# A change to a kernel

A Trainium2 kernel in raw Bass. Each change is traced through the code before it is run; then its result is given, and at the end why.

## The inputs

From the reference program:

~~~python
kernel_name = 'mk_cond_seq_d2_seqx_r2_e0bc66'
~~~

The reference program's inputs, by name, type and shape:

~~~text
x: float32 [2, 2048, 512]
cond_1024: float32 [2, 512]
L0_cond_W_ada: float32 [512, 3072]
L0_cond_b_ada: float32 [3072]
L0_cond_scale1: float32 [512]
L0_cond_W_qkv: float32 [512, 1536]
L0_cond_b_qkv: float32 [1536]
L0_cond_W_out: float32 [512, 512]
L0_cond_b_out: float32 [512]
L0_cond_scale2: float32 [512]
L0_cond_W_ff1: float32 [512, 2048]
L0_cond_b_ff1: float32 [2048]
L0_cond_W_ff2: float32 [2048, 512]
L0_cond_b_ff2: float32 [512]
L1_cond_ln_g: float32 [512]
L1_cond_ln_b: float32 [512]
L1_cond_Wg: float32 [512, 512]
L1_cond_bg: float32 [512]
L1_cond_Wb: float32 [512, 512]
L1_cond_bb: float32 [512]
L1_cond_Wqkv: float32 [1536, 512]
L1_cond_bqkv: float32 [1536]
L1_cond_Wp: float32 [512, 512]
L1_cond_bp: float32 [512]
L1_cond_W1: float32 [2048, 512]
L1_cond_b1: float32 [2048]
L1_cond_W2: float32 [512, 2048]
L1_cond_b2: float32 [512]
~~~

## The kernel

This version passes the check below. Parts that the changes do not touch are left out, as marked.

~~~python
from contextlib import ExitStack
import concourse.bass as bass
from concourse import mybir
F32 = mybir.dt.float32
F32R = mybir.dt.float32r
ALU = mybir.AluOpType
ACT = mybir.ActivationFunctionType
AX = mybir.AxisListType
ds = bass.ds
P = 128
D = 512
C = D // P
EPS = 1e-5
SCALE0, SHIFT0, SCALE1, SHIFT1, SCALE2, SHIFT2, GATE0, GBIAS0, GATE1, GBIAS1 = range(10)
MODS = 10
COLS = 6
def wait(eng, sem, value):
    if not isinstance(value, int) or value > 0:
        eng.wait_ge(sem, value)
def live(index, count):
    return not isinstance(index, int) or 0 <= index < count
def back(j, u, lag):
    t = u - lag
    return 2 * j + t, t % 2, j + t // 2
def pipeline(eng, steps, head, tail, step):
    for s in range(head):
        step(*divmod(s, 2))
    with eng.Fori(head // 2, (steps - tail) // 2) as j:
        for u in range(2):
            step(j, u)
    for s in range(steps - tail, steps):
        step(*divmod(s, 2))
def triple(pe, out, lhs, rhs, start, stop):
    pe.matmul(out, lhs[1], rhs[0], start=start, stop=False)
    pe.matmul(out, lhs[0], rhs[1], start=False, stop=False)
    return pe.matmul(out, lhs[0], rhs[0], start=False, stop=stop)
class Memory:
    def __init__(self, nc, stack, phase):
        self.nc, self.stack, self.phase = nc, stack, phase
        self.sems = []
    def sb(self, name, shape, dt=F32):
        return self.stack.enter_context(self.nc.sbuf_tensor(f"{self.phase}_{name}", shape, dt))
    def ps(self, name, shape, dt=F32):
        return self.stack.enter_context(self.nc.psum_tensor(f"{self.phase}_{name}", shape, dt))
    def sem(self, name):
        self.sems.append(self.stack.enter_context(self.nc.semaphore(f"{self.phase}_{name}")))
        return self.sems[-1]
    def clear(self):
        with self.nc.Block() as block:
            @block.gpsimd
            def _(pool):
                for sem in self.sems:
                    pool.sem_clear(sem)
class Weights:
    def __init__(self, mem, chunks):
        self.chunks = chunks
        self.stage = [mem.sb(f"wstage{n}", [P, 2048]) for n in range(2)]
        self.loaded = [mem.sem(f"w_loaded{n}") for n in range(2)]
        self.hi_done = mem.sem("w_hi_done")
        self.lo_done = mem.sem("w_lo_done")
    def staged(self, n):
        a = self.chunks[n][0].shape[1]
        return self.stage[n % 2][:].rearrange("p (a b) -> p a b", a=a)
    def load(self, sp):
        for n, (source, _, _) in enumerate(self.chunks):
            wait(sp, self.lo_done, n - 1)
            sp.dma_start(self.staged(n), source).then_inc(self.loaded[n % 2], 16)
    def round_hi(self, act):
        for n, (_, hi, _) in enumerate(self.chunks):
            act.wait_ge(self.loaded[n % 2], 16 * (n // 2 + 1))
            act.activation(hi, self.staged(n), ACT.Copy).then_inc(self.hi_done, 1)
    def rest_lo(self, dve):
        for n, (_, hi, lo) in enumerate(self.chunks):
            dve.wait_ge(self.hi_done, n + 1)
            dve.tensor_tensor(lo, self.staged(n), hi.bitcast(F32), ALU.subtract).then_inc(self.lo_done, 1)
    def wait_split(self, pe):
        pe.wait_ge(self.lo_done, len(self.chunks))
def modulation(nc, dram, mods, ident, cols):
    with ExitStack() as stack:
        m = Memory(nc, stack, "mod")
        B = 2
        VEC = ["scale1", "scale2", "b_out", "b_ff2", "ln_g", "ln_b"]
# ... lines 83 to 103 left out
        MADE = [SCALE0, SCALE1, SCALE2, SHIFT2, GBIAS0, GBIAS1]
        RAW = {SHIFT0: 0, GATE0: 2, SHIFT1: 3, GATE1: 5}
# ... lines 106 to 135 left out
        def _(act):
            act.wait_ge(cond_done, 1)
            act.activation(sig[:], cond[:], ACT.Exp, scale=-1.0).then_inc(exp_done, 1)
# ... lines 139 to 183 left out
def column(cols, row, b, c):
    return cols[:, ds(b * (COLS * C) + (row * C + c), 1)]
def window_attention(nc, dram, x, x1, mods, ident, cols, T):
    N = T // P
    WPB = N // 2
    H, DH = 8, 64
    with ExitStack() as stack:
# ... lines 191 to 243 left out
        STEPS, HEAD, TAIL = N + 4, 4, 4
        def score(h):
            return ps_s[:, h % 2, (h // 2) * P:(h // 2 + 1) * P]
# ... lines 247 to 277 left out
            def step(j, u):
                w, p, _ = back(j, u, 0)
                if live(w, N):
                    wait(pool, sq_done, w + 1)
                    pool.tensor_tensor(var[:, p:p + 1], ss[:, p:p + 1], eps[:], ALU.add).then_inc(var_done, 1)
                    wait(pool, var_done, w + 1)
                    pool.tensor_tensor(rstd[:, p:p + 1], var[:, p:p + 1], half[:], ALU.pow).then_inc(rstd_done, 1)
                w, p, k = back(j, u, 3)
                if live(w, N):
                    wait(pool, xres_loaded[p], 16 * (k + 1))
                    pool.tensor_tensor(xres[:, p], xres[:, p], gbias[:, ds(w // WPB, 1), :].rearrange("p a d -> p (a d)"),
                                       ALU.add).then_inc(xres_done, 1)
# ... lines 290 to 399 left out
            def project(w, p, n):
                for c in range(C):
                    mm = triple(pe, ps_mm[:, n % 2, :], (hh[:, p, c, :], hl[:, p, c, :]),
                                [x_[:, c, n * D:(n + 1) * D] for x_ in wqkv], c == 0, c == C - 1)
                mm.then_inc(qkv_mm, 1)
# ... lines 405 to 467 left out
def feed_forward(nc, dram, x1, x2, mods, ident, cols, T):
    NB = T // D
    BPB = NB // 2
    F = 4 * D
    J = F // P
    K = 4
    with ExitStack() as stack:
# ... lines 475 to 488 left out
            def _(dve):
                weights.rest_lo(dve)
                weights.wait_split(dve)
# ... lines 492 to 521 left out
        STEPS, HEAD, TAIL = NB + 1, 2, 1
        TURN = {3 * k + 3: k for k in range(K)}
# ... lines 524 to 531 left out
                def load_res(k):
                    wait(sp, x2_done, K * b1 + k - 1)
                    sp.dma_start(xres[:, k % 2], x1[ds((b1 * K + k) * P, P), :]).then_inc(xres_loaded[k % 2], 16)
                def store(k):
                    wait(sp, x2_done, K * b1 + k + 1)
                    sp.dma_start(x2[ds((b1 * K + k) * P, P), :], xo[:, k % 2]).then_inc(stored[k % 2], 16)
# ... lines 538 to 578 left out
        def _(act):
            def step(j, u):
                b0, _, _ = back(j, u, 0)
                b1, _, _ = back(j, u, 1)
                for c_ in range(J):
                    if live(b1, NB):
                        wait(act, f1_mm, J * b1 + c_ + 1)
                        wait(act, gl_done, J * b1 + c_ - 1)
                        act.activation(g[:, c_ % 2], ps_f[:, c_ % 2, :], ACT.Gelu_apprx_tanh,
                                       bias=cols[:, 48 + c_:49 + c_]).then_inc(gelu_done, 1)
                    if live(b0, NB) and c_ % 3 == 1 and c_ // 3 < K:
                        k = c_ // 3
                        wait(act, x_loaded[k % 2], 16 * (2 * b0 + k // 2 + 1))
                        act.activation(sq[:], xw[:, k % 2], ACT.Square, scale=D ** -0.5, accum_out=ss[:, k % 2:k % 2 + 1]).then_inc(sq_done, 1)
                    if live(b0, NB) and c_ in TURN:
                        k = TURN[c_]
                        wait(act, xt_mm, K * b0 + k + 1)
# ... lines 596 to 602 left out
        def _(dve):
            dve.wait_ge(const_loaded, 64)
            def step(j, u):
                b0, q0, _ = back(j, u, 0)
                b1, _, _ = back(j, u, 1)
                for c_ in range(J):
                    p = c_ % 2
                    if live(b0, NB) and c_ % 3 == 2 and c_ // 3 < K:
                        k = c_ // 3
                        wait(dve, rstd_done, K * b0 + k + 1)
                        wait(dve, xt_mm, K * b0 + k - 1)
                        dve.tensor_scalar(xn[:, k % 2], xw[:, k % 2], rstd[:, k % 2:k % 2 + 1], None, ALU.mult).then_inc(xn_done, 1)
                    if live(b1, NB):
# ... lines 616 to 619 left out
                        dve.tensor_tensor(gl[:, p], g[:, p], gh[:, p].bitcast(F32), ALU.subtract).then_inc(gl_done, 1)
                    if live(b0, NB) and c_ in TURN:
                        k = TURN[c_]
                        at = slice(k * P, (k + 1) * P)
# ... lines 624 to 641 left out
        def _(pe):
            def step(j, u):
                b0, _, _ = back(j, u, 0)
                b1, q1, _ = back(j, u, 1)
                for c_ in range(J + 1):
                    if c_ < J and live(b1, NB):
                        if c_ == 0:
                            wait(pe, hl_done, K * b1 + K)
# ... lines 650 to 653 left out
                        mm.then_inc(f1_mm, 1)
                    if live(b0, NB) and c_ in TURN:
                        k = TURN[c_]
                        wait(pe, xn_done, K * b0 + k + 1)
# ... lines 658 to 660 left out
                        mm.then_inc(xt_mm, 1)
                    if c_ > 0 and live(b1, NB):
                        f = c_ - 1
                        wait(pe, gl_done, J * b1 + f + 1)
# ... lines 665 to 671 left out
def project_qkv(nc, dram, x2, q_hl, k_hl, v_d, ident, cols, T):
    NB = T // D
    BPB = NB // 2
    K = 4
    G = 2 * C
    with ExitStack() as stack:
# ... lines 678 to 706 left out
        STEPS, HEAD, TAIL = NB + 1, 2, 1
        M = G + K
        TURN = {2 + 3 * k: k for k in range(K)}
        @block.sync
        def _(sp):
            weights.load(sp)
            sp.dma_start(bv[:], dram["b_v1"].partition_broadcast(P)).then_inc(const_loaded, 16)
            def step(j, u):
                b0, _, _ = back(j, u, 0)
                b1, _, _ = back(j, u, 1)
                def load(k):
                    wait(sp, xn_done, K * b0 + k - 1)
                    sp.dma_start(xw[:, k % 2], x2[ds((b0 * K + k) * P, P), :]).then_inc(x_loaded[k % 2], 16)
                for k in range(2):
                    if live(b0, NB):
                        load(k)
                for n in range(M):
                    if live(b1, NB):
                        if n < G:
                            to, c = (q_hl, n) if n < C else (k_hl, n - C)
                            wait(sp, fl_done, G * b1 + n + 1)
                            sp.dma_start(to[0, ds(b1 // BPB * D + c * P, P), ds(b1 % BPB * D, D)], fh[:, n % 2].bitcast(F32)).then_inc(f_stored[n % 2], 16)
                            sp.dma_start(to[1, ds(b1 // BPB * D + c * P, P), ds(b1 % BPB * D, D)], fl[:, n % 2].bitcast(F32)).then_inc(f_stored[n % 2], 16)
                        else:
                            k = n - G
                            wait(sp, v_done, K * b1 + k + 1)
                            sp.dma_start(v_d[ds(b1 // BPB * D, D), ds(b1 % BPB * D + k * P, P)].rearrange("(g t) f -> t g f", t=P),
                                         vo[:, k % 2].rearrange("t (g f) -> t g f", g=C)).then_inc(v_stored[k % 2], 16)
                    if live(b0, NB) and n in (2, 5):
                        load(2 if n == 2 else 3)
            pipeline(sp, STEPS, HEAD, TAIL, step)
            for p in range(2):
                sp.wait_ge(f_stored[p], 32 * (G // 2) * NB)
                sp.wait_ge(v_stored[p], 16 * (K // 2) * NB)
        @block.gpsimd
        def _(pool):
            pool.memset(half[:], -0.5).then_inc(pow_set, 1)
            pool.memset(eps[:], EPS).then_inc(pow_set, 1)
            pool.wait_ge(pow_set, 2)
            def step(j, u):
                b0, _, _ = back(j, u, 0)
                for k in range(K):
                    p = k % 2
                    if live(b0, NB):
                        wait(pool, mv_done, K * b0 + k + 1)
                        pool.tensor_tensor(var[:, p:p + 1], mv[:, p, 1:2], eps[:], ALU.add).then_inc(var_done, 1)
                        wait(pool, var_done, K * b0 + k + 1)
                        pool.tensor_tensor(rstd[:, p:p + 1], var[:, p:p + 1], half[:], ALU.pow).then_inc(rstd_done, 1)
            pipeline(pool, STEPS, HEAD, TAIL, step)
        @block.scalar
        def _(act):
            weights.round_hi(act)
            def step(j, u):
                b0, _, _ = back(j, u, 0)
                b1, _, _ = back(j, u, 1)
                for n in range(M):
                    if live(b1, NB) and n < G:
                        wait(act, p_mm, M * b1 + n + 1)
                        wait(act, fl_done, G * b1 + n - 1)
                        act.activation(f[:, n % 2], ps_p[:, n % 4, :], ACT.Identity, bias=cols[:, 64 + n:65 + n]).then_inc(f_done, 1)
                    if live(b0, NB) and n in TURN:
                        k = TURN[n]
                        wait(act, xt_mm, K * b0 + k + 1)
                        wait(act, hl_done, K * b0 + k - 1)
                        for c in range(C):
                            a = act.activation(hf[:, k % 2, c], ps_x[:, k % 2, c * P:(c + 1) * P], ACT.Identity,
                                               scale=column(cols, SCALE2, b0 // BPB, c), bias=column(cols, SHIFT2, b0 // BPB, c))
                        a.then_inc(affine_done, 1)
            pipeline(act, STEPS, HEAD, TAIL, step)
        @block.vector
        def _(dve):
            weights.rest_lo(dve)
            dve.wait_ge(const_loaded, 16)
            def step(j, u):
                b0, q0, _ = back(j, u, 0)
                b1, _, _ = back(j, u, 1)
                def stats(k):
                    p = k % 2
                    wait(dve, x_loaded[p], 16 * (2 * b0 + k // 2 + 1))
                    dve.bn_stats(st[:, p], xw[:, p]).then_inc(stat_done, 1)
                    wait(dve, stat_done, K * b0 + k + 1)
                    wait(dve, rstd_done, K * b0 + k - 1)
                def aggregate(k):
                    p = k % 2
                    dve.bn_aggr(mv[:, p], st[:, p]).then_inc(mv_done, 1)
                def normalise(k):
                    p = k % 2
                    wait(dve, mv_done, K * b0 + k + 1)
                    wait(dve, rstd_done, K * b0 + k + 1)
                    wait(dve, xt_mm, K * b0 + k - 1)
                    dve.tensor_scalar(xn[:, p], xw[:, p], mv[:, p, 0:1], rstd[:, p:p + 1], ALU.subtract, ALU.mult).then_inc(xn_done, 1)
                for n in range(M):
                    if live(b0, NB) and n % 3 == 0:
                        stats(n // 3)
                    if live(b0, NB) and n % 3 == 1:
                        normalise(n // 3)
                    if live(b1, NB) and n < G:
                        p = n % 2
                        wait(dve, f_done, G * b1 + n + 1)
                        wait(dve, f_stored[p], 32 * ((G // 2) * b1 + n // 2))
                        dve.tensor_copy(fh[:, p], f[:, p]).then_inc(fh_done, 1)
                        wait(dve, fh_done, G * b1 + n + 1)
                        dve.tensor_tensor(fl[:, p], f[:, p], fh[:, p].bitcast(F32), ALU.subtract).then_inc(fl_done, 1)
                    if live(b1, NB) and n >= G:
                        k = n - G
                        wait(dve, p_mm, M * b1 + n + 1)
                        wait(dve, v_stored[k % 2], 16 * (2 * b1 + k // 2))
                        dve.tensor_tensor(vo[:, k % 2], ps_p[:, n % 4, :], bv[:], ALU.add).then_inc(v_done, 1)
                    if live(b0, NB) and n % 3 == 0:
                        aggregate(n // 3)
                    if live(b0, NB) and n in TURN:
                        k = TURN[n]
                        at = slice(k * P, (k + 1) * P)
                        wait(dve, affine_done, K * b0 + k + 1)
                        wait(dve, p_mm, M * (b0 - 1))
                        dve.tensor_copy(hh[:, q0, :, at], hf[:, k % 2]).then_inc(hh_done, 1)
                        wait(dve, hh_done, K * b0 + k + 1)
                        dve.tensor_tensor(hl[:, q0, :, at], hf[:, k % 2], hh[:, q0, :, at].bitcast(F32),
                                          ALU.subtract).then_inc(hl_done, 1)
            pipeline(dve, STEPS, HEAD, TAIL, step)
        @block.tensor
        def _(pe):
            weights.wait_split(pe)
            def step(j, u):
                b0, _, _ = back(j, u, 0)
                b1, q1, _ = back(j, u, 1)
                for n in range(M):
                    if live(b1, NB):
                        if n == 0:
                            wait(pe, hl_done, K * b1 + K)
                        if n < 4:
                            wait(pe, v_done, K * (b1 - 1) + n + 1)
                        else:
                            wait(pe, f_done, G * b1 + n - 3)
                        for c in range(C):
                            if n < G:
                                mm = triple(pe, ps_p[:, n % 4, :], [x_[:, c, n * P:(n + 1) * P] for x_ in w],
                                            (hh[:, q1, c, :], hl[:, q1, c, :]), c == 0, c == C - 1)
                            else:
                                at = slice((n - G) * P, (n - G + 1) * P)
                                mm = triple(pe, ps_p[:, n % 4, :], (hh[:, q1, c, at], hl[:, q1, c, at]),
                                            [x_[:, c, 2 * D:3 * D] for x_ in w], c == 0, c == C - 1)
                        mm.then_inc(p_mm, 1)
                    if live(b0, NB) and n in TURN:
                        k = TURN[n]
                        wait(pe, xn_done, K * b0 + k + 1)
                        wait(pe, affine_done, K * b0 + k - 1)
                        for c in range(C):
                            mm = pe.transpose(ps_x[:, k % 2, c * P:(c + 1) * P], xn[:, k % 2, c * P:(c + 1) * P], ident[:])
                        mm.then_inc(xt_mm, 1)
            pipeline(pe, STEPS, HEAD, TAIL, step)
def full_attention(nc, ident_src, q_hl, k_hl, v_d, o_t, T):
    HG, HD = 4, 32
    S = T // 2
    KT = S // P
    QB = S // D
    ITEMS = 2 * C * QB
    U = KT * HG
    RING = 4
    BANKS = 3
    EARLY = {14: 4, 15: 3}
    AHEAD = [5, 4, 4, 3, 2, 4, 6, 4, 4, 6, 4, 5, 6, 0, 0, 0]
    SPLIT = 5
    TURN = 13
    first_block = sum(EARLY.values())
    AHEAD_AT = [first_block + sum(AHEAD[:k]) for k in range(KT + 1)]
    EARLY_AT = {k: sum(EARLY[i] for i in EARLY if i < k) for k in EARLY}
    assert AHEAD_AT[KT] == U
    PE_SUMS = (5, 8, 11, 13, 15)
    POOL_SUMS = [k for k in range(KT) if k not in PE_SUMS]
    POOL_OPS = len(POOL_SUMS) - 1
    pool_after = {k: max(n, 1) for n, k in enumerate(POOL_SUMS)}
    LOOP = 8
    def count(item, per_item, done):
        return per_item * item + (done + per_item)
    with ExitStack() as stack:
        m = Memory(nc, stack, "att")
        kst = [m.sb(f"kst{n}", [98, HG, S], F32R) for n in range(2)]
        qst = [m.sb(f"qst{n}", [98, HG, D], F32R) for n in range(4)]
        vt = [m.sb(f"vt{n}", [P, KT, HG * HD]) for n in range(2)]
        prob = m.sb("prob", [P, RING, HG, D])
        acc = m.sb("acc", [P, 2, HG, D])
        scale = m.sb("scale", [P, HD])
        mx = m.sb("mx", [P, U])
        m16 = m.sb("m16", [P, 16])
        ident = m.sb("ident", [P, P])
        nmh = m.sb("nmh", [16, 2, P], F32R)
        nml = m.sb("nml", [16, 2, P], F32R)
        oraw = m.sb("oraw", [P, D])
        rec = m.sb("rec", [P, D])
        on = m.sb("on", [P, D])
        ps_st = m.ps("ps_st", [P, BANKS, D])
        ps_mx = m.ps("ps_mx", [P, BANKS, D])
        ps_o = m.ps("ps_o", [P, D])
        ps_sum = m.ps("ps_sum", [P, D])
        s = m.sem
        const_done, ident_loaded, o_stored = s("const_done"), s("ident_loaded"), s("o_stored")
        q_loaded = [s(f"q_loaded{n}") for n in range(4)]
        k_loaded, v_loaded, negmax_loaded = ([s(f"{x}{n}") for n in range(2)] for x in ("k_loaded", "v_loaded", "negmax_loaded"))
        ahead_mm, max_done, allmax_done, allmax_mm, negmax_done = (s(n) for n in (
            "ahead_mm", "max_done", "allmax_done", "allmax_mm", "negmax_done"))
        half_max = s("half_max")
        score_mm, exp_done, pv_mm, pool_done, sum_mm, rec_done, oraw_done, on_done = (s(n) for n in (
            "score_mm", "exp_done", "pv_mm", "pool_done", "sum_mm", "rec_done", "oraw_done", "on_done"))
        block = stack.enter_context(nc.Block())
        def drive(eng, ahead, tile, flush):
            ahead()
            for kt in range(SPLIT):
                tile(0, 0, kt)
            with eng.Fori(0, ITEMS // LOOP - 1) as j:
                for r in range(LOOP):
                    for kt in range(SPLIT, KT):
                        tile(j, r, kt)
                    for kt in range(SPLIT):
                        tile(j, r + 1, kt)
            j = ITEMS // LOOP - 1
            for r in range(LOOP):
                for kt in range(SPLIT, KT):
                    tile(j, r, kt)
                if r + 1 < LOOP:
                    for kt in range(SPLIT):
                        tile(j, r + 1, kt)
            flush()
        @block.sync
        def _(sp):
            def load_q(j, r):
                n = 2 * j + r // QB
                for row, part in ((0, 0), (1, 1), (2, 0)):
                    sp.dma_start(qst[r % 4][HD * row:HD * row + HD].bitcast(F32),
                                 q_hl[part, ds(n * P, P), r % QB * D:(r % QB + 1) * D].rearrange(
                                     "(h d) t -> d h t", d=HD)).then_inc(q_loaded[r % 4], 16)
            def load_kv(j, r):
                n = 2 * j + r // QB
                p = (r // QB) % 2
                for row, part in ((0, 0), (1, 0), (2, 1)):
                    sp.dma_start(kst[p][HD * row:HD * row + HD].bitcast(F32),
                                 k_hl[part, ds(n * P, P), :].rearrange(
                                     "(h d) t -> d h t", d=HD)).then_inc(k_loaded[p], 16)
                sp.dma_start(vt[p][:].rearrange("p k f -> p (k f)"), v_d[ds(n * P, P), :]).then_inc(v_loaded[p], 16)
            def load_negmax(j, r):
                wait(sp, negmax_done, count(LOOP * j + r, 1, 1))
                for row, t in ((96, nmh), (97, nml)):
                    sp.dma_start(qst[r % 4][row:row + 1].bitcast(F32).rearrange("o h (t q) -> o (h t) q", q=P),
                                 t[:, r % 2, :].bitcast(F32)).then_inc(negmax_loaded[r % 2], 16)
            def store(j, r):
                item = LOOP * j + r
                n = 2 * j + r // QB
                wait(sp, on_done, count(item, 1, 1))
                sp.dma_start(o_t[ds(n * P, P), r % QB * D:(r % QB + 1) * D], on[:]).then_inc(o_stored, 16)
            def ahead():
                sp.dma_start(ident[:], ident_src).then_inc(ident_loaded, 16)
                load_q(0, 0)
                load_kv(0, 0)
                load_q(0, 1)
                load_negmax(0, 0)
            def tile(j, r, kt):
                item = LOOP * j + r
                if kt == 3 and not (isinstance(item, int) and item == 0):
                    store(j, r - 1)
                if kt == 4:
                    wait(sp, score_mm, count(item, U, 0))
                    wait(sp, pv_mm, count(item, KT, 0))
                    if r % QB == 0 and live(item + QB, ITEMS):
                        load_kv(j, r + QB)
                    if live(item + 2, ITEMS):
                        load_q(j, r + 2)
                if kt == TURN and live(item + 1, ITEMS):
                    load_negmax(j, r + 1)
            def flush():
                store(ITEMS // LOOP - 1, LOOP - 1)
                sp.wait_ge(o_stored, 16 * ITEMS)
            drive(sp, ahead, tile, flush)
        @block.gpsimd
        def _(pool):
            pool.sem_inc(pool_done, POOL_OPS)
            pool.memset(scale[:], float(D) ** 0.5).then_inc(const_done, 1)
            for n in range(2):
                pool.wait_ge(const_done, n + 1)
                pool.memset(kst[n][96:98].bitcast(F32), 1.0).then_inc(const_done, 1)
            def tile(j, r, kt):
                item = LOOP * j + r
                if kt in POOL_SUMS and kt != POOL_SUMS[0]:
                    wait(pool, exp_done, count(item, U, HG * (kt + 1)))
                    a = acc[:, r % 2]
                    if kt == POOL_SUMS[1]:
                        wait(pool, sum_mm, count(item - 2, 1, 1))
                        first = prob[:, POOL_SUMS[0] % RING]
                    else:
                        wait(pool, pool_done, count(item, POOL_OPS, pool_after[kt] - 1))
                        first = a
                    pool.tensor_tensor(a, first, prob[:, kt % RING], ALU.add).then_inc(pool_done, 1)
            drive(pool, lambda: None, tile, lambda: None)
        @block.scalar
        def _(act):
            act.sem_inc(exp_done, U)
            act.sem_inc(oraw_done, 1)
            def copy_out(j, r):
                item = LOOP * j + r
                wait(act, pv_mm, count(item, KT, KT))
                wait(act, on_done, count(item - 1, 1, 1))
                act.activation(oraw[:], ps_o[:], ACT.Copy).then_inc(oraw_done, 1)
            def tile(j, r, kt):
                item = LOOP * j + r
                for h in range(HG):
                    wait(act, score_mm, count(item, U, HG * kt + h + 1))
                    if h == 0:
                        wait(act, pv_mm, count(item, KT, kt - RING + 1))
                        old = (kt - RING) % KT
                        if old in POOL_SUMS:
                            of = item if kt >= RING else item - 1
                            wait(act, pool_done, count(of, POOL_OPS, pool_after[old]))
                    act.activation(prob[:, kt % RING, h], ps_st[:, (HG * kt + h) % BANKS, :], ACT.Exp).then_inc(exp_done, 1)
                    if kt == 0 and h == 3 and not (isinstance(item, int) and item == 0):
                        copy_out(j, r - 1)
            drive(act, lambda: None, tile, lambda: copy_out(ITEMS // LOOP - 1, LOOP - 1))
        @block.vector
        def _(dve):
            for sem, n in ((max_done, U), (allmax_done, 1), (negmax_done, 1), (rec_done, 2), (on_done, 1)):
                dve.sem_inc(sem, n)
            def reduce_blocks(j, r, a, b):
                item = LOOP * j + r
                for n in range(a, b):
                    wait(dve, ahead_mm, count(item, U, n + 1))
                    if n == 0:
                        wait(dve, allmax_done, count(item, 1, 0))
                    dve.tensor_reduce(mx[:, n:n + 1], ps_mx[:, n % BANKS, :], AX.X, ALU.max).then_inc(max_done, 1)
                    if n == U - 1:
                        wait(dve, max_done, count(item, U, U))
                        wait(dve, allmax_mm, item)
                        dve.tensor_reduce(m16[:], mx[:].rearrange("p (b k) -> p b k", b=16), AX.X, ALU.max,
                                          negate=True).then_inc(allmax_done, 1)
            def split_max(j, r):
                item = LOOP * j + r
                wait(dve, allmax_mm, item + 1)
                wait(dve, negmax_loaded[r % 2], 32 * (4 * j + r // 2))
                dve.tensor_copy(nmh[:, r % 2], ps_mx[0:16, 1, 0:P]).then_inc(half_max, 1)
                wait(dve, half_max, item + 1)
                dve.tensor_tensor(nml[:, r % 2], ps_mx[0:16, 1, 0:P], nmh[:, r % 2].bitcast(F32), ALU.subtract).then_inc(negmax_done, 1)
            def finish(j, r, part):
                item = LOOP * j + r
                at = slice(part * D // 2, (part + 1) * D // 2)
                if part == 0:
                    wait(dve, sum_mm, count(item, 1, 1))
                    wait(dve, on_done, count(item, 1, 0))
                dve.reciprocal(rec[:, at], ps_sum[:, at]).then_inc(rec_done, 1)
                if part == 1:
                    wait(dve, rec_done, count(item, 2, 2))
                    wait(dve, oraw_done, count(item, 1, 1))
                    wait(dve, o_stored, 16 * item)
                    dve.tensor_tensor(on[:], oraw[:], rec[:], ALU.mult).then_inc(on_done, 1)
            def ahead():
                reduce_blocks(0, 0, 0, U)
                split_max(0, 0)
                reduce_blocks(0, 1, 0, first_block)
            def tile(j, r, kt):
                item = LOOP * j + r
                if live(item + 1, ITEMS):
                    reduce_blocks(j, r + 1, AHEAD_AT[kt], AHEAD_AT[kt + 1])
                    if kt == TURN:
                        split_max(j, r + 1)
                if kt in EARLY and live(item + 2, ITEMS):
                    reduce_blocks(j, r + 2, EARLY_AT[kt], EARLY_AT[kt] + EARLY[kt])
                if kt in (3, 4) and not (isinstance(item, int) and item == 0):
                    finish(j, r - 1, kt - 3)
            def flush():
                for part in range(2):
                    finish(ITEMS // LOOP - 1, LOOP - 1, part)
            drive(dve, ahead, tile, flush)
        @block.tensor
        def _(pe):
            for sem, n in ((ahead_mm, U), (score_mm, U), (pv_mm, KT), (sum_mm, 1)):
                pe.sem_inc(sem, n)
            pe.wait_ge(const_done, 3)
            pe.wait_ge(ident_loaded, 16)
            def blocks(j, r, a, b):
                item = LOOP * j + r
                for n in range(a, b):
                    if n == 0:
                        wait(pe, q_loaded[r % 4], 48 * (2 * j + r // 4 + 1))
                        wait(pe, k_loaded[(r // QB) % 2], 48 * (j + r // (2 * QB) + 1))
                        wait(pe, max_done, count(item, U, 0))
                    elif n == 1:
                        wait(pe, negmax_done, count(item, 1, 0))
                    elif n >= BANKS:
                        wait(pe, max_done, count(item, U, n - BANKS + 1))
                    h, t, k = n // 16, (n // 4) % 4, n % 4
                    pe.matmul(ps_mx[:, n % BANKS, :], qst[r % 4][0:96, h, t * P:(t + 1) * P],
                              kst[(r // QB) % 2][0:96, h, k * D:(k + 1) * D], start=True, stop=True).then_inc(ahead_mm, 1)
            def turn_max(j, r):
                item = LOOP * j + r
                wait(pe, allmax_done, count(item, 1, 1))
                pe.transpose(ps_mx[0:16, 1, 0:P], m16[:], ident[:]).then_inc(allmax_mm, 1)
            def score(j, r, kt, h):
                item = LOOP * j + r
                n = HG * kt + h
                if n == 0:
                    wait(pe, negmax_loaded[r % 2], 32 * (4 * j + r // 2 + 1))
                    wait(pe, exp_done, count(item, U, 0))
                elif n >= BANKS:
                    wait(pe, exp_done, count(item, U, n - BANKS + 1))
                pe.matmul(ps_st[:, n % BANKS, :], kst[(r // QB) % 2][:, h, kt * P:(kt + 1) * P], qst[r % 4][:, h, :],
                          start=True, stop=True).then_inc(score_mm, 1)
            def add_sums(rhs, start, stop):
                for h in range(HG):
                    mm = pe.matmul(ps_sum[HD * h:HD * h + HD, :], scale[:], rhs[:, h, :], start=start, stop=stop,
                                   skip_group_check=True)
                return mm
            def values(j, r, kt):
                item = LOOP * j + r
                p = (r // QB) % 2
                wait(pe, exp_done, count(item, U, HG * (kt + 1)))
                if kt == 0:
                    wait(pe, oraw_done, count(item, 1, 0))
                    wait(pe, v_loaded[p], 16 * (j + r // (2 * QB) + 1))
                if kt in PE_SUMS:
                    if kt == PE_SUMS[0]:
                        wait(pe, rec_done, count(item, 2, 0))
                    add_sums(prob[:, kt % RING], kt == PE_SUMS[0], False)
                for h in range(HG):
                    mm = pe.matmul(ps_o[HD * h:HD * h + HD, :], vt[p][:, kt, HD * h:HD * h + HD], prob[:, kt % RING, h, :],
                                   start=kt == 0, stop=kt == KT - 1, skip_group_check=True)
                mm.then_inc(pv_mm, 1)
            def finish(j, r):
                wait(pe, pool_done, count(LOOP * j + r, POOL_OPS, POOL_OPS))
                add_sums(acc[:, r % 2], False, True).then_inc(sum_mm, 1)
            def ahead():
                blocks(0, 0, 0, U)
                turn_max(0, 0)
                blocks(0, 1, 0, first_block)
            def tile(j, r, kt):
                item = LOOP * j + r
                first = isinstance(item, int) and item == 0
                if kt in EARLY:
                    of, a, b = r + 2, EARLY_AT[kt], EARLY_AT[kt] + EARLY[kt]
                else:
                    of, a, b = r + 1, AHEAD_AT[kt], AHEAD_AT[kt + 1]
                if not live(LOOP * j + of, ITEMS):
                    a = b
                early = (b - a + 1) // 2
                cut = [a, a + early // 2, a + early, a + early + (b - a - early) // 2, b]
                score(j, r, kt, 0)
                blocks(j, of, cut[0], cut[1])
                score(j, r, kt, 1)
                blocks(j, of, cut[1], cut[2])
                if kt > 0:
                    values(j, r, kt - 1)
                elif not first:
                    values(j, r - 1, KT - 1)
                if kt == TURN and live(item + 1, ITEMS):
                    turn_max(j, r + 1)
                score(j, r, kt, 2)
                blocks(j, of, cut[2], cut[3])
                score(j, r, kt, 3)
                blocks(j, of, cut[3], cut[4])
                if kt == 3 and not first:
                    finish(j, r - 1)
            def flush():
                values(ITEMS // LOOP - 1, LOOP - 1, KT - 1)
                finish(ITEMS // LOOP - 1, LOOP - 1)
            drive(pe, ahead, tile, flush)
def output(nc, dram, o_t, x2, out, mods, T):
    N = T // P
    WPB = N // 2
    with ExitStack() as stack:
        m = Memory(nc, stack, "out")
        w = [m.sb(f"w{n}", [P, C, D], F32R) for n in range(2)]
        weights = Weights(m, [(dram["wp_t"].rearrange("(c p) n -> p c n", p=P), *(x_[:] for x_ in w))])
        bp = m.sb("bp", [P, D])
        scale = m.sb("scale", [P, 2, D])
        shift = m.sb("shift", [P, 2, D])
        ot = m.sb("ot", [P, 2, C, P])
        oh = m.sb("oh", [P, 2, C, P], F32R)
        ol = m.sb("ol", [P, 2, C, P], F32R)
        xres = m.sb("xres", [P, 2, D])
        h1 = m.sb("h1", [P, 2, D])
        hs = m.sb("hs", [P, 2, D])
        st = m.sb("st", [P, 2, 6])
        mv = m.sb("mv", [P, 2, 2])
        var = m.sb("var", [P, 2])
        half = m.sb("half", [P, 1])
        eps = m.sb("eps", [P, 1])
        rstd = m.sb("rstd", [P, 2])
        ln = m.sb("ln", [P, 2, D])
        y = m.sb("y", [P, 2, D])
        ps = m.ps("ps", [P, 2, D])
        s = m.sem
        const_loaded, pow_set = s("const_loaded"), s("pow_set")
        o_loaded, xres_loaded, stored = ([s(f"{x_}{n}") for n in range(2)] for x_ in ("o_loaded", "xres_loaded", "stored"))
        oh_done, ol_done, mm_done, xres_done, h1_done, stat_done, mv_done, var_done, rstd_done, ln_done, scaled_done, hs_done, y_done = (
            s(n) for n in ("oh_done", "ol_done", "mm_done", "xres_done", "h1_done", "stat_done", "mv_done", "var_done",
                           "rstd_done", "ln_done", "scaled_done", "hs_done", "y_done"))
        block = stack.enter_context(nc.Block())
        STEPS, HEAD, TAIL = N + 2, 2, 2
        def of_batch(t, w_):
            return t[:, ds(w_ // WPB, 1), :].rearrange("p a d -> p (a d)")
        @block.sync
        def _(sp):
            weights.load(sp)
            sp.dma_start(bp[:], dram["b_p"].partition_broadcast(P)).then_inc(const_loaded, 16)
            for b in range(2):
                sp.dma_start(scale[:, b], mods[b, SCALE2].partition_broadcast(P)).then_inc(const_loaded, 16)
                sp.dma_start(shift[:, b], mods[b, SHIFT2].partition_broadcast(P)).then_inc(const_loaded, 16)
            def step(j, u):
                w0, p0, _ = back(j, u, 0)
                if live(w0, N):
                    wait(sp, ol_done, w0 - 1)
                    sp.dma_start(ot[:, p0], o_t[ds(w0 // WPB * D, D), ds(w0 % WPB * P, P)].rearrange("(c p) t -> p c t", p=P)).then_inc(o_loaded[p0], 16)
                    wait(sp, h1_done, w0 - 1)
                    sp.dma_start(xres[:, p0], x2[ds(w0 * P, P), :]).then_inc(xres_loaded[p0], 16)
                w2, p2, _ = back(j, u, 2)
                if live(w2, N):
                    wait(sp, y_done, w2 + 1)
                    sp.dma_start(out[ds(w2 * P, P), :], y[:, p2]).then_inc(stored[p2], 16)
            pipeline(sp, STEPS, HEAD, TAIL, step)
            for p in range(2):
                sp.wait_ge(stored[p], 16 * (N // 2))
        @block.gpsimd
        def _(pool):
            pool.memset(half[:], -0.5).then_inc(pow_set, 1)
            pool.memset(eps[:], EPS).then_inc(pow_set, 1)
            pool.wait_ge(pow_set, 2)
            pool.wait_ge(const_loaded, 80)
            def step(j, u):
                w0, p0, k0 = back(j, u, 0)
                w1, p1, _ = back(j, u, 1)
                if live(w1, N):
                    wait(pool, mv_done, w1 + 1)
                    pool.tensor_tensor(var[:, p1:p1 + 1], mv[:, p1, 1:2], eps[:], ALU.add).then_inc(var_done, 1)
                    wait(pool, var_done, w1 + 1)
                    pool.tensor_tensor(rstd[:, p1:p1 + 1], var[:, p1:p1 + 1], half[:], ALU.pow).then_inc(rstd_done, 1)
                if live(w0, N):
                    wait(pool, xres_loaded[p0], 16 * (k0 + 1))
                    pool.tensor_tensor(xres[:, p0], xres[:, p0], bp[:], ALU.add).then_inc(xres_done, 1)
                if live(w1, N):
                    wait(pool, y_done, w1 - 1)
                    pool.tensor_tensor(hs[:, p1], h1[:, p1], of_batch(shift, w1), ALU.add).then_inc(hs_done, 1)
            pipeline(pool, STEPS, HEAD, TAIL, step)
        @block.scalar
        def _(act):
            weights.round_hi(act)
            def step(j, u):
                w0, p0, k0 = back(j, u, 0)
                if live(w0, N):
                    wait(act, o_loaded[p0], 16 * (k0 + 1))
                    wait(act, mm_done, w0 - 1)
                    act.activation(oh[:, p0], ot[:, p0], ACT.Copy).then_inc(oh_done, 1)
            pipeline(act, STEPS, HEAD, TAIL, step)
        @block.vector
        def _(dve):
            weights.rest_lo(dve)
            dve.wait_ge(const_loaded, 80)
            def step(j, u):
                w0, p0, _ = back(j, u, 0)
                w1, p1, _ = back(j, u, 1)
                w2, p2, k2 = back(j, u, 2)
                if live(w0, N):
                    wait(dve, oh_done, w0 + 1)
                    wait(dve, mm_done, w0 - 1)
                    dve.tensor_tensor(ol[:, p0], ot[:, p0], oh[:, p0].bitcast(F32), ALU.subtract).then_inc(ol_done, 1)
                if live(w1, N):
                    wait(dve, mm_done, w1 + 1)
                    wait(dve, xres_done, w1 + 1)
                    wait(dve, hs_done, w1 - 1)
                    dve.tensor_tensor(h1[:, p1], ps[:, p1, :], xres[:, p1], ALU.add).then_inc(h1_done, 1)
                    wait(dve, h1_done, w1 + 1)
                    dve.bn_stats(st[:, p1], h1[:, p1]).then_inc(stat_done, 1)
                    wait(dve, stat_done, w1 + 1)
                if live(w2, N):
                    wait(dve, rstd_done, w2 + 1)
                    dve.tensor_scalar(ln[:, p2], h1[:, p2], mv[:, p2, 0:1], rstd[:, p2:p2 + 1], ALU.subtract, ALU.mult).then_inc(ln_done, 1)
                if live(w1, N):
                    dve.bn_aggr(mv[:, p1], st[:, p1]).then_inc(mv_done, 1)
                if live(w2, N):
                    wait(dve, ln_done, w2 + 1)
                    dve.tensor_tensor(ln[:, p2], ln[:, p2], of_batch(scale, w2), ALU.mult).then_inc(scaled_done, 1)
                    wait(dve, scaled_done, w2 + 1)
                    wait(dve, hs_done, w2 + 1)
                    wait(dve, stored[p2], 16 * k2)
                    dve.tensor_tensor(y[:, p2], ln[:, p2], hs[:, p2], ALU.add).then_inc(y_done, 1)
            pipeline(dve, STEPS, HEAD, TAIL, step)
        @block.tensor
        def _(pe):
            weights.wait_split(pe)
            def step(j, u):
                w0, p0, _ = back(j, u, 0)
                if live(w0, N):
                    wait(pe, ol_done, w0 + 1)
                    wait(pe, h1_done, w0 - 1)
                    for c in range(C):
                        mm = triple(pe, ps[:, p0, :], (oh[:, p0, c], ol[:, p0, c]), [x_[:, c, :] for x_ in w], c == 0, c == C - 1)
                    mm.then_inc(mm_done, 1)
            pipeline(pe, STEPS, HEAD, TAIL, step)
def build(nc, dram, out):
    nc.disable_value_cache = True
    T = out.shape[0]
    x1 = nc.dram_tensor("x1", [T, D], F32, kind="Internal").ap()
    x2 = nc.dram_tensor("x2", [T, D], F32, kind="Internal").ap()
    mods = nc.dram_tensor("mods", [2, MODS, D], F32, kind="Internal").ap()
    q_hl = nc.dram_tensor("q_hl", [2, 2 * D, T // 2], F32, kind="Internal").ap()
    k_hl = nc.dram_tensor("k_hl", [2, 2 * D, T // 2], F32, kind="Internal").ap()
    v_d = nc.dram_tensor("v_d", [2 * D, T // 2], F32, kind="Internal").ap()
    o_t = nc.dram_tensor("o_t", [2 * D, T // 2], F32, kind="Internal").ap()
    with nc.sbuf_tensor("ident", [P, P], F32) as ident, nc.sbuf_tensor("cols", [P, 72], F32) as cols:
        modulation(nc, dram, mods, ident, cols)
        window_attention(nc, dram, dram["x"], x1, mods, ident, cols, T)
        feed_forward(nc, dram, x1, x2, mods, ident, cols, T)
        project_qkv(nc, dram, x2, q_hl, k_hl, v_d, ident, cols, T)
    full_attention(nc, dram["ident"], q_hl, k_hl, v_d, o_t, T)
    output(nc, dram, o_t, x2, out, mods, T)
def kernel(**inputs):
    import numpy as np
    import concourse.bacc as bacc
    from concourse.bass_utils import run_bass_kernel_spmd
    x = np.asarray(inputs["x"])
    B, L, _ = x.shape
    DH = 64
# ... lines 1323 to 1346 left out
    dram = {k[3:]: nc.dram_tensor(k, list(v.shape), mybir.dt.from_np(v.dtype), kind="ExternalInput").ap()
            for k, v in arrays.items()}
    out = nc.dram_tensor("out", [B * L, D], F32, kind="ExternalOutput").ap()
# ... lines 1350 to 1353 left out
~~~

## The check

Each version is built for the chip and then run in the instruction-level simulator with its race detector on. The run must end, and the outputs must be finite and agree with the reference within bounds. A version can fail by a data race, a semaphore race, a deadlock, NaN or inf, wrong values, a read of memory that it has not written, or a refusal by the build. The simulator fills memory that was never written with NaN and refuses most reads of bytes that still belong to an earlier tile.

## Change 1, to the kernel above

~~~diff
--- before.py
+++ after.py
@@ -864,15 +864,15 @@
     U = KT * HG
     RING = 4
     BANKS = 3
-    EARLY = {14: 4, 15: 3}
-    AHEAD = [5, 4, 4, 3, 2, 4, 6, 4, 4, 6, 4, 5, 6, 0, 0, 0]
+    EARLY = {14: 4, 15: 4}
+    AHEAD = [6, 4, 4, 3, 2, 4, 4, 6, 4, 4, 6, 5, 4, 0, 0, 0]
     SPLIT = 5
     TURN = 13
     first_block = sum(EARLY.values())
     AHEAD_AT = [first_block + sum(AHEAD[:k]) for k in range(KT + 1)]
     EARLY_AT = {k: sum(EARLY[i] for i in EARLY if i < k) for k in EARLY}
     assert AHEAD_AT[KT] == U
-    PE_SUMS = (5, 8, 11, 13, 15)
+    PE_SUMS = (3, 6, 9, 12, 15)
     POOL_SUMS = [k for k in range(KT) if k not in PE_SUMS]
     POOL_OPS = len(POOL_SUMS) - 1
     pool_after = {k: max(n, 1) for n, k in enumerate(POOL_SUMS)}
~~~

### Trace

1. Hunk lines, all in `full_attention` (KT=16, U=64, BANKS=3):
 - `EARLY` at kt 15 goes from 3 to 4, so `first_block` goes from 7 to 8. This touches `ps_mx`, `mx`, `ahead_mm` and `max_done`.
 - `AHEAD` is redistributed over kt 0..12.
 - `PE_SUMS` becomes (3,6,9,12,15). This touches `ps_sum`, `acc`, the `prob` ring, `pool_done`, `rec_done` and `sum_mm`.

2. `AHEAD` sums to 6+4+4+3+2+4+4+6+4+4+6+5+4 = 56, and 56+8 = 64, so the assert holds. `AHEAD_AT` = 8,14,18,22,25,27,31,35,41,45,49,55,60,64, then 64 to the end. All 64 blocks come before TURN=13, so `turn_max` in `ps_mx` bank 1 still follows the reductions through `allmax_done`.

3. Do the early blocks of item+2 find their inputs? At kt 14 blocks 0..3 are issued, and at kt 15 blocks 4..7. Block 0 waits on `q_loaded`, `k_loaded` and `max_done`; block 1 waits on `negmax_done`; later ones wait on `max_done` at n-2. The loads for item+2 go out at kt 4 of the item. PE and DVE both use `EARLY_AT` = 0 and 4, and the next item resumes at 8. The prologue also runs 0..7 on both engines. This part is consistent.

4. Pool list: `POOL_SUMS` = [0,1,2,4,5,7,8,10,11,13,14], so `POOL_OPS` is 10. `pool_after` is 1,1,2,3,4,5,6,7,8,9,10. The pool op at kt 4 waits for `pool_done` 2 ops in, at kt 14 for 9. `sem_inc(pool_done, POOL_OPS)` uses the same constant.

5. Can ACT overwrite a `prob` slot too soon? At kt 7 the old tile is 3, now a PE sum. ACT waits on `pv_mm` at 4 within the item, and the increment comes on the last PV matmul of `values(3)`, after the sums matmuls in PE program order. The Trainium skill's tensor engine page says matmuls complete in program order, so that covers the sums read. At kt 1 the old tile is 13, and ACT waits for 9 pool ops of the previous item. The ring is guarded.

6. Where does `ps_sum` restart? `values` of kt runs one tile later, so the start=True matmuls for kt 3 are issued in PE tile 4. `finish(j, r - 1)` ends PE tile 3, so the previous group closes before the new start. The order on PE is right. The start must also wait for DVE's reads: `wait(pe, rec_done, count(item, 2, 0))`, which is 2*item+2.

7. When is that count reached? DVE seeds `rec_done` with 2. Its `finish(j, r - 1, kt - 3)` gives part 0 at tile 3 and part 1 at tile 4. For item 0 the wait is 2, already met. For item 1 it is 4, needing both reciprocals of item 0, the second in DVE tile (0,1,4).

8. Does DVE reach that second reciprocal while PE stands in `values(3)`? DVE tile 4 first runs `reduce_blocks(j, r + 1, AHEAD_AT[4], AHEAD_AT[5])`, blocks 25 and 26 of item 2. Only afterwards comes `if kt in (3, 4) ... finish`. Block 26 needs `wait(dve, ahead_mm, count(item, U, n + 1))`, that is 64*2+27+64 = 219.

9. Which PE instruction supplies 219? In PE tile 4, a=25, b=27, early=(2+1)//2=1. `cut` = [25, 25, 26, 26, 27]. The order is score 0, nothing, score 1, block 25, `values(j, r, 3)`, score 2, nothing, score 3, block 26. Block 26 therefore lies behind `values(3)` in PE's stream, and `ahead_mm` stands at 218.

10. The cycle at item 1, kt 4: PE waits for `rec_done` >= 4 before block 26. `rec_done` is 3 after part 0. DVE waits for `ahead_mm` >= 219 before part 1. Both waits sit in program order on their own engines, and no other engine increments either semaphore. Before the change the first PE sum was kt 5, issued in tile 6, when part 1 needed only the blocks of tile 4 and was reachable.

11. Could anything else release it? Part 0 at tile 3 needs `sum_mm` from PE's finish at the end of tile 3, which needs 10 pool ops of item 0; that completes. `live(item + 1, ITEMS)` is true for item 1, so the reductions are not skipped. Item 0 passes its own tile 4 with `rec_done` 2. No timing avoids the cycle.

12. Weighing: block counts, pool counts and ring guards agree, with no earlier race found in item 0. The stall between PE's `rec_done` wait and DVE's `ahead_mm` wait is certain on every schedule and is met in the second item. The forecast is a deadlock.

Verdict before the run: it deadlocks (chance of passing: 3 in 100).

### Result

The version deadlocked.

~~~text
DeadlockException: Deadlock detected!
simulate(): machine quiescent with 40 timeline(s) still parked — deadlock:
  core 0 I-17877: parked on SemWait { wait: SyncWait { sync_type: semaphore, id: 230, ant_name: Some("att_score_mm"), wait_mode: sem_ge_reg, wait_value: None, wait_reg: Some("Activation_tmp_17874") }, receive_overhead_ns: 8 }
  core 0 I-26281: parked on SemWait { wait: SyncWait { sync_type: semaphore, id: 224, ant_name: Some("att_ahead_mm"), wait_mode: sem_ge_reg, wait_value: None, wait_reg: Some("DVE_tmp_26278") }, receive_overhead_ns: 7 }
  core 0 I-33909: parked on SemWait { wait: SyncWait { sync_type: semaphore, id: 235, ant_name: Some("att_rec_done"), wait_mode: sem_ge_reg, wait_value: None, wait_reg: Some("PE_tmp_33906") }, receive_overhead_ns: 29 }
[cut]
~~~

## Trying a fix

Step 10 found this cycle: in the cut message I-33909 is PE on `att_rec_done`, I-26281 DVE on `att_ahead_mm`, and I-17877 ACT starved on `att_score_mm`. A repair must issue the second reciprocal before tile 4's reductions; moving it keeps every retuned table.

~~~diff
--- before.py
+++ after.py
@@ -1067,6 +1067,7 @@
                 if kt in EARLY and live(item + 2, ITEMS):
                     reduce_blocks(j, r + 2, EARLY_AT[kt], EARLY_AT[kt] + EARLY[kt])
-                if kt in (3, 4) and not (isinstance(item, int) and item == 0):
-                    finish(j, r - 1, kt - 3)
+                if kt == 3 and not (isinstance(item, int) and item == 0):
+                    finish(j, r - 1, 0)
+                    finish(j, r - 1, 1)
             def flush():
                 for part in range(2):
~~~

Both reciprocals now follow the reductions of tile 3 and need only `sum_mm` from the end of PE tile 3, so `rec_done` reaches 4 before any wait for block 25 or 26. The final multiply needs `oraw_done` and `o_stored`, which do not depend on PE tile 4. Counts per item stay the same, and `ps_sum` still restarts after both reads. The remaining risk is a fault in the new tables that the stall hid; the recount shows none. Chance of passing: 93 in 100.

The patched version passed the check.

The run bears out the cause and shows no further fault in the new tables under the check; the patched version was not run on a chip. The patch cures the cycle and keeps the change. It gives up the split `finish`: the multiply, with its `oraw_done` and `o_stored` waits, now precedes tile 4's reductions. "must issue the second reciprocal before tile 4's reductions" is too strong: before block 26's is enough, and issuing `values` after block 26 on PE is another place. "need only `sum_mm`" omits part 0's `on_done` wait.

## Why change 1 failed

Two in-order instruction streams must not each wait for an increment that lies behind the other's wait. The rule comes from the semaphore waits in the program order of PE and DVE. Before the change, a PE sum reached its wait for the reciprocals only after PE had issued all the blocks of tile 4. A chip would hang too, since the two waits form a cycle in the program.

The trace in hindsight. The forecast was right, and for the real cause. Steps 8 to 10 decided it, and their numbers recount correctly.

Two side remarks in step 3 are false. "The loads for item+2 go out at kt 4 of the item" holds for q only: K goes out through `load_kv(j, r + QB)`, with QB = 4, at items where `r % QB == 0`. "later ones wait on `max_done` at n-2" misses block 2, which has no such wait, since the branch begins at `n >= BANKS` with BANKS = 3.

Neither touches the verdict. No second fault was named, and the patched version passed with the new tables unchanged.

To carry over. When a first use of a shared accumulator moves to an earlier tile, find the tile where the other engine frees it, and check that nothing this engine's stream places after the wait is needed before that release.
